# Edge aggregation regrouped to one 64-column window per unit, with accumulation and node-stage scheduling moved earlier

A Trainium2 kernel in raw Bass, reviewed for correctness before it was run.

## The reference

~~~python
import numpy as np
import jax
import jax.numpy as jnp
def _softmax(x, axis=-1):
    return jax.nn.softmax(x, axis=axis)
def _gelu(x):
    return jax.nn.gelu(x, approximate=True)
def _silu(x):
    return jax.nn.silu(x)
def _sigmoid(x):
    return jax.nn.sigmoid(x)
def _layernorm(x, axis=-1, eps=1e-05):
    m = jnp.mean(x, axis=axis, keepdims=True)
    v = jnp.var(x, axis=axis, keepdims=True)
    return (x - m) / jnp.sqrt(v + eps)
def _scatter_add(tgt, idx, src, axis=0):
    return tgt.at[idx].add(src)
def _segment_sum(src, seg, n):
    return jax.ops.segment_sum(src, seg, n)
kernel_name = 'mk_gnn_resnorm_d2_gnn_r8_2f79fb'
def setup_inputs(seed: int=0):
    np.random.seed(seed)
    _w = jnp.asarray
    def _rec_inputs():
        import jax
        import jax.numpy as jnp
        _gk = jax.random.key(seed)
        x = -0.0001006 + 1 * jax.random.normal(jax.random.fold_in(_gk, 1), (6250, 96), jnp.float32)
        _s = jax.random.randint(jax.random.fold_in(_gk, 2), (50000,), 0, 6250, jnp.int32)
        _d = jax.random.randint(jax.random.fold_in(_gk, 3), (50000,), 0, 6250, jnp.int32)
        _loop = jnp.arange(6250, dtype=jnp.int32)
        src = jnp.concatenate([_s, _d, _loop])
        dst = jnp.concatenate([_d, _s, _loop])
        _o = jnp.argsort(dst, stable=True)
        src = src[_o]
        dst = dst[_o]
        edge_attr_96 = -4.21973e-06 + 0.0999841 * jax.random.normal(jax.random.fold_in(_gk, 12), (106250, 96), jnp.float32)
        return (x, src, dst, edge_attr_96)
    x, src, dst, edge_attr_96 = _rec_inputs()
    def _L0_gnn_setup():
        import jax, jax.numpy as jnp
        import numpy as np
        N_NODES = 6250
        N_EDGES = 100000
        HID = 96
        def _gelu(x):
            return jax.nn.gelu(x, approximate=False)
        key = jax.random.key(seed)
        ks = jax.random.split(key, 12)
        s = 1.0 / np.sqrt(HID)
        return {'x_feat': jax.random.normal(ks[0], (N_NODES, HID), jnp.float32), 'bases': jax.random.normal(ks[1], (N_EDGES, HID), jnp.float32) * 0.1, 'W_pre': jax.random.normal(ks[2], (HID, HID), jnp.float32) * s, 'b_pre': jax.random.normal(ks[3], (HID,), jnp.float32) * s, 'W1': jax.random.normal(ks[4], (HID, HID), jnp.float32) * s, 'b1': jax.random.normal(ks[5], (HID,), jnp.float32) * s, 'W2': jax.random.normal(ks[6], (HID, HID), jnp.float32) * s, 'b2': jax.random.normal(ks[7], (HID,), jnp.float32) * s, 'src': jax.random.randint(ks[8], (N_EDGES,), 0, N_NODES, jnp.int32), 'dst': jax.random.randint(ks[9], (N_EDGES,), 0, N_NODES, jnp.int32)}
    _L0_gnn_all = _L0_gnn_setup()
    _L0_gnn_in = {k: v for k, v in _L0_gnn_all.items() if k in ('W_pre', 'b_pre', 'W1', 'b1', 'W2', 'b2')}
    del _L0_gnn_all
    def _L1_gnn_setup():
        import jax, jax.numpy as jnp
        import numpy as np
        N_NODES = 6250
        N_EDGES = 100000
        D_IN = 96
        D_OUT = 96
        key = jax.random.key(seed)
        k1, k2, k3, k4, k5, k6 = jax.random.split(key, 6)
        x = jax.random.normal(k1, (N_NODES, D_IN), dtype=jnp.float32)
        edge_index = jax.random.randint(k2, (2, N_EDGES), 0, N_NODES, dtype=jnp.int32)
        W_lin = jax.random.normal(k3, (D_OUT, D_IN), dtype=jnp.float32) * 0.1
        b_lin = jax.random.normal(k4, (D_OUT,), dtype=jnp.float32) * 0.1
        W_root = jax.random.normal(k5, (D_OUT, D_IN), dtype=jnp.float32) * 0.1
        b_root = jax.random.normal(k6, (D_OUT,), dtype=jnp.float32) * 0.1
        return {'x': x, 'edge_index': edge_index, 'W_lin': W_lin, 'b_lin': b_lin, 'W_root': W_root, 'b_root': b_root}
    _L1_gnn_all = _L1_gnn_setup()
    _L1_gnn_in = {k: v for k, v in _L1_gnn_all.items() if k in ('W_lin', 'b_lin', 'W_root', 'b_root')}
    del _L1_gnn_all
    return {'x': x, 'src': src, 'dst': dst, 'edge_attr_96': edge_attr_96, 'L0_gnn_W_pre': _L0_gnn_in['W_pre'], 'L0_gnn_b_pre': _L0_gnn_in['b_pre'], 'L0_gnn_W1': _L0_gnn_in['W1'], 'L0_gnn_b1': _L0_gnn_in['b1'], 'L0_gnn_W2': _L0_gnn_in['W2'], 'L0_gnn_b2': _L0_gnn_in['b2'], 'L1_gnn_W_lin': _L1_gnn_in['W_lin'], 'L1_gnn_b_lin': _L1_gnn_in['b_lin'], 'L1_gnn_W_root': _L1_gnn_in['W_root'], 'L1_gnn_b_root': _L1_gnn_in['b_root']}
def reference(x, src, dst, edge_attr_96, L0_gnn_W_pre, L0_gnn_b_pre, L0_gnn_W1, L0_gnn_b1, L0_gnn_W2, L0_gnn_b2, L1_gnn_W_lin, L1_gnn_b_lin, L1_gnn_W_root, L1_gnn_b_root):
    import jax
    import jax.numpy as jnp
    def _L0_gnn_ref(x_feat, bases, W_pre, b_pre, W1, b1, W2, b2, src, dst):
        import jax, jax.numpy as jnp
        import numpy as np
        N_NODES = 6250
        N_EDGES = 100000
        HID = 96
        def _gelu(x):
            return jax.nn.gelu(x, approximate=False)
        n = x_feat.shape[0]
        h = _gelu(x_feat @ W_pre + b_pre)
        msg = h[src] * bases
        aggr = jax.ops.segment_sum(msg, dst, num_segments=n)
        x = x_feat + aggr
        y = _gelu(_gelu(x @ W1 + b1) @ W2 + b2)
        return x + y
    def _L1_gnn_ref(x, edge_index, W_lin, b_lin, W_root, b_root):
        import jax, jax.numpy as jnp
        import numpy as np
        N_NODES = 6250
        N_EDGES = 100000
        D_IN = 96
        D_OUT = 96
        src, dst = (edge_index[0], edge_index[1])
        n = x.shape[0]
        deg = jax.ops.segment_sum(jnp.ones(src.shape[0], dtype=x.dtype), dst, num_segments=n)
        dinv = jax.lax.rsqrt(jnp.maximum(deg, 1.0))
        norm = dinv[src] * dinv[dst]
        h = x @ W_lin.T + b_lin
        msgs = h[src] * norm[:, None]
        agg = jax.ops.segment_sum(msgs, dst, num_segments=n)
        out = agg + x @ W_root.T + b_root
        return jax.nn.relu(out)
    edge_index = jnp.stack([src, dst])
    x = _layernorm(x + _L0_gnn_ref(x, edge_attr_96, L0_gnn_W_pre, L0_gnn_b_pre, L0_gnn_W1, L0_gnn_b1, L0_gnn_W2, L0_gnn_b2, src, dst), axis=-1)
    x = _layernorm(x + _L1_gnn_ref(x, edge_index, L1_gnn_W_lin, L1_gnn_b_lin, L1_gnn_W_root, L1_gnn_b_root), axis=-1)
    return x
_drawn_inputs = setup_inputs
def setup_inputs(seed=0):
    import zlib
    import numpy as np
    out = dict(_drawn_inputs(seed))
    spreads = {}
    factors = {'L0_gnn_b_pre': 3.805}
    for name, (base, spread) in spreads.items():
        noise = np.random.default_rng([zlib.crc32(name.encode()), seed]).standard_normal(out[name].shape)
        drawn = base * np.exp(spread * noise) if base else spread * noise
        out[name] = jnp.asarray(drawn.astype(out[name].dtype))
    for name, factor in factors.items():
        out[name] = (out[name] * factor).astype(out[name].dtype)
    return out
~~~

## The kernel before

This version passed the check below.

Parts that the change does not touch are left out, as marked.

~~~python
from contextlib import ExitStack
import concourse.bass as bass
from concourse import mybir
F32 = mybir.dt.float32
BF16 = mybir.dt.bfloat16
I32 = mybir.dt.int32
ALU = mybir.AluOpType
ACT = mybir.ActivationFunctionType
AX = mybir.AxisListType
P = 128
N_NODES, D = 6250, 96
N_EDGES = 106250
EPS = 1e-5
UT = 5
GU = 3
BODY_TILES = N_EDGES // P
REM = N_EDGES - BODY_TILES * P
UNITS = BODY_TILES // UT
TAILS = [P] * (BODY_TILES - UNITS * UT) + [REM]
ALL_UNITS = UNITS + 1
COLS = BODY_TILES + 1
WIDE = 52
GROUPS = WIDE + UNITS - WIDE * GU
GT = GU * UT
WIDE_COLS = WIDE * GT
LAST_COL = (UNITS - 1) * UT
WIN = 128
NARROW = 64
WINDOWS = -(-N_NODES // WIN)
GS, ES, MS = 8, 4, 5
EARLY = 5
EARLY_TILES = EARLY * UT
ROWS_AT = 12
CT = 4
CN = CT * P
NT = -(-N_NODES // P)
NP = NT * P
REST = N_NODES - (NT - 1) * P
WHOLE = tuple(range(0, NT, CT)) + (NT,)
FINE = (0,) + tuple(range(3, NT - 5, CT)) + (NT - 4, NT - 2, NT)
CHUNKS = len(WHOLE) - 1
CUTS = len(FINE) - 1
BATCHES = -(-EARLY_TILES // CT)
XT_AT = (0, 1, 4, 8, CHUNKS)
PHASES = (16, 8)
RATE, RATE_LAST = 1.25, (1.5, 2, 3, 3, 5, 8)
TWO_FROM = 8
LATER = 2
ZS = 5
BY_VECTOR = 2
WD = 5
NW = N_NODES // WD
PAIRS = NW // 2
PK = -(-PAIRS // P)
WK = 2 * PK
KC = NT * WD
BP = 4
BUILDS = -(-PAIRS // BP)
GW = 25
GD = GW * WD
STORES = N_NODES // GD
DN = 2 * GD
SPANS = N_NODES // DN
PS = 8
SPLIT = 12
UPPER = N_NODES - SPLIT * DN
FLAG_AT = 1
BUILD_AT = 3
BUILD_STEP = 0.65
CREDIT = (11.0, 14.0)
LEAST = ((124, 8), (ALL_UNITS - 12, 4), (ALL_UNITS, 2))
SETS = (0, 5, 10, 15, 20, 25, 30, 35, 40, 45, 48, 50)
FINALS = len(SETS) - 1
ROWS = (slice(0, GD // 16 * 16), slice(GD // 16 * 16, GD))
EAGER = 5
EAGER_SPANS = SETS[EAGER] // 2
LOADED = (0, 1, 2, 3, 7, 4, 5, 6)
LOAD_AT, LOAD_STEP = 116, 4
assert REM > 0 and UT * D <= 512 and EARLY <= GS and NW * WD == N_NODES
assert NT % CT == 1 and len(TAILS) == 1 and SETS[-1] == STORES and STORES % 2 == 0 and STORES * GD == N_NODES
assert UNITS % 2 == 0
assert CUTS - 1 == next(c for c in range(CUTS) if FINE[c] == NT - 2) and FINE[CUTS - 2] == NT - 4
def needed(c):
    part = min(FINE[c + 1] * P, N_NODES) / N_NODES
    edges = N_EDGES * part + 4.4 * (N_EDGES * part * (1 - part)) ** 0.5 + 20
    units = min(-(-int(edges) // (P * UT)), UNITS)
    return GROUPS if c == CUTS - 1 else group_of(units - 1) + 1
def group_of(u):
    return min(u // GU if u < WIDE * GU else WIDE + u - WIDE * GU, GROUPS - 1)
def by_bank(u):
    return u % 2 == 0
def reach(g):
    return WIN if g < WIDE else NARROW
def first_unit(g):
    return g * GU if g < WIDE else WIDE * GU + g - WIDE
def last_unit(g):
    return UNITS if g == GROUPS - 1 else first_unit(g + 1) - 1
def sizes(u):
    return [P] * UT if u < UNITS else TAILS
def tiles_of_cut(c):
    return FINE[c + 1] - FINE[c]
def last_pair_of(k):
    return (k * GW + GW - 1) // 2
def span_end(e):
    return DN * e + DN
def span_chunk(e):
    return next(c for c in range(CUTS) if FINE[c + 1] * P >= span_end(e))
def phases_of(c):
    return [p for p in range(PHASES[0]) if c < TWO_FROM or p not in (3, 14, 15)]
def schedule():
    order, pieces, runs = [], [], []
    added = [min(last_unit(g) + LATER, ALL_UNITS) for g in range(GROUPS)]
    steps = {u: [] for u in range(ALL_UNITS)}
    at = 0
    for c in range(CUTS - 1):
        at = max(at, added[needed(c) - 1] + 1)
        rate = RATE if c < CUTS - 7 else RATE_LAST[c - (CUTS - 7)]
        phases = phases_of(c)
        for i, p in enumerate(phases):
            steps[min(at + int(i / rate), UNITS)].append((p, c))
        at = at + int((len(phases) - 1) / rate) + 1
    known, summed, apart = 0, [0] * SPANS, [None] * SPANS
    stored = [ALL_UNITS] * STORES
    built = BUILD_AT + int((BUILDS - 1) * BUILD_STEP)
    open_run, waiting, credit = [], [], 0.0
    def upto(e):
        return min(known, CUTS - 2 if e < EAGER_SPANS else CUTS - 1)
    def begin(e):
        to = upto(e)
        is_apart = span_chunk(e) >= known
        takes = None if is_apart else apart[e]
        apart[e] = len(runs) if is_apart else None
        runs.append([e, None, is_apart, takes])
        return [(e, c, len(runs) - 1, c == summed[e], c == to - 1) for c in range(summed[e], to)]
    def emit_piece(u):
        e, c, r, first, last = open_run.pop(0)
        order.append(("piece", len(pieces)))
        pieces.append((e, c, r, first, last))
        runs[r][1] = len(pieces) - 1
        summed[e] = c + 1
        if last:
            waiting.append((u, r))
    def pick(u, least):
        best, most = None, least - 1
        for e in range(SPANS):
            ready = span_chunk(e) < known or e >= SPLIT
            if ready and stored[2 * e + 1] + 4 <= u:
                gain = FINE[upto(e)] - FINE[summed[e]]
                if gain > most:
                    best, most = e, gain
        return best
    def flush(u):
        while waiting and waiting[0][0] < u:
            order.append(("dense", waiting.pop(0)[1]))
    def next_piece(u, least):
        if not open_run:
            e = pick(u, least)
            if e is not None:
                while len(waiting) > 2:
                    order.append(("dense", waiting.pop(0)[1]))
                open_run.extend(begin(e))
        if open_run:
            emit_piece(min(u, UNITS))
    order += [("meta", 0), ("edges", 0)]
    for u in range(ALL_UNITS):
        order.append(("unit", u))
        if u >= ALL_UNITS - GS:
            order.append(("back", u - (ALL_UNITS - GS)))
        if u == FLAG_AT:
            order.append(("flag", 0))
        order += [("add", g) for g in range(GROUPS) if added[g] == u]
        flush(u)
        order += [("store", k) for k in range(STORES) if stored[k] == u]
        if u >= LOAD_AT and (u - LOAD_AT) % LOAD_STEP == 0 and (u - LOAD_AT) // LOAD_STEP < len(LOADED):
            order.append(("load", LOADED[(u - LOAD_AT) // LOAD_STEP]))
        credit += CREDIT[u > built]
        pairs = []
        for j in range(BUILDS):
            if BUILD_AT + int(j * BUILD_STEP) == u:
                order.append(("build", j))
                pairs += range(j * BP, min(j * BP + BP, PAIRS))
        slots = max(len(pairs), 2 * CT)
        for i in range(slots):
            for k, (p, c) in enumerate(steps[u]):
                if k * slots // len(steps[u]) == i:
                    order.append(("step0", p, c))
                    if p == phases_of(c)[-1]:
                        known = c + 1
            if i == 2 and u < UNITS and by_bank(u + 1):
                order.append(("edges", u + 1))
            if i < len(pairs):
# ... lines 192 to 195 left out
            if credit >= CT:
                was = len(pieces)
                if open_run or not (waiting and u <= built + 1):
                    next_piece(u, next(n for until, n in LEAST if u < until))
                if len(pieces) > was:
# ... lines 201 to 227 left out
def build(nc, x, xT_in, src, dst, first, tile_first, tile_rows, edge, edge_tail, W_pre, b_pre, W1, b1, W2, b2,
          WlinT, b_lin, WrootT, b_root, out):
    with ExitStack() as ctx:
        def sb(name, shape, dt=F32):
            return ctx.enter_context(nc.sbuf_tensor(name, shape, dt))
        def sem(name):
            return ctx.enter_context(nc.semaphore(name))
        def sems(name):
            return [sem(name + "_r0"), sem(name + "_r1")]
        table = [nc.dram_tensor("table_h", (NP, D), F32).ap(),
                 nc.dram_tensor("table_t", (NP, D), F32).ap()]
        x2_hbm = nc.dram_tensor("x2_hbm", (NP, D), F32).ap()
        counts_hbm = nc.dram_tensor("counts_hbm", (STORES, P, NT * GD), BF16).ap()
# ... lines 241 to 325 left out
        def bank(name, shape):
            return ctx.enter_context(nc.psum_tensor(name, shape, F32))
# ... lines 328 to 477 left out
        def back(c):
            return gath[0:GD, place_of(c) * UT:place_of(c) * UT + tiles_in(c, SETS)]
        def by_rows(tab, c):
            return tab[set_nodes(c), :].rearrange("(t p) d -> p t d", p=GD)
        def by_vector(c):
            return c >= FINALS - BY_VECTOR
        def of_its_kind(n, c):
            return n // FINALS * BY_VECTOR + c - (FINALS - BY_VECTOR) if by_vector(c) else \
                n // FINALS * (FINALS - BY_VECTOR) + c
        def set_bank(c):
            return (bank_q[0], bank_q[1], edges_ps, seg, seg_odd, bank_a, bank_b)[c % 7]
        def group_sum(g):
            return (seg, seg_odd)[g % 2][0:D + 1, 0:reach(g)]
        def turned_set(c):
            return set_bank(c)[0:GD, 0:tiles_in(c, SETS) * (D + 1)].rearrange("p (t d) -> p t d", d=D + 1)
        def per_node(v, tiles):
            return v.unsqueeze(2).to_broadcast([P, tiles, D])
        def gathers_before(u):
            return sum(16 * len(sizes(v)) for v in range(EARLY, u + 1) if v % GS == u % GS)
        def edges_landed(u):
            return sum(16 * (1 if v < UNITS else len(TAILS)) for v in range(u + 1) if v % ES == u % ES)
        def batch(b):
            return range(b * CT, min((b + 1) * CT, EARLY_TILES))
        def second_bank(c):
            return bank_b if c >= TWO_FROM else bank_a
        def pair_bank(m):
            return (bank_q[0], bank_b)[m % 2]
        def pairs_in(j):
            return min(BP, PAIRS - j * BP)
        def slot_tiles(u):
            s = u % GS
# ... lines 509 to 516 left out
        def _(sp):
# ... lines 518 to 521 left out
            sp.wait_ge(s_pad, 1)
            sp.dma_start(dsts[:, 0:COLS - 1], dst[0]).then_inc(s_dst, 16)
            sp.dma_start(base[:], first.partition_broadcast(P)).then_inc(s_dst, 16)
            sp.dma_start(dsts[0:REM, COLS - 1:COLS], dst[1]).then_inc(s_dst, 16)
            sp.dma_start(srcs[:, EARLY_TILES:COLS - 1], src[0][:, EARLY_TILES:]).then_inc(s_src, 16)
            sp.dma_start(srcs[0:REM, COLS - 1:COLS], src[1]).then_inc(s_src, 16)
            def load_edges(u):
                s = u % ES
# ... lines 530 to 644 left out
            with sp.If_ne(flag_reg, 0):
                with sp.Fori(0, UNITS) as g:
                    sp.wait_ge(s_lmsg, g + 1)
                    sp.dma_start(edg[:, 0].rearrange("p j d -> p (j d)"),
                                 edge[bass.ds(g * P, P), :]).then_inc(s_ledge, 16)
                sp.wait_ge(s_lmsg, UNITS + 1)
                for j, k in enumerate(TAILS):
                    sp.dma_start(edg[0:k, 0, j, :], edge_tail[j * P:j * P + k, :]
# ... lines 653 to 660 left out
        def _(pool):
# ... lines 662 to 696 left out
            def mean_and_var(n, c):
# ... lines 698 to 707 left out
                pool.wait_ge(s_mean[1], k * 2 + 2)
                pool.tensor_scalar(q, q, D / 4.0, None, ALU.mult).then_inc(s_sum, 1)
                pool.tensor_tensor(m, even, odd, ALU.add)
                pool.wait_ge(s_sum, k + 1)
# ... lines 712 to 715 left out
            with pool.If_ne(flag_reg, 0):
                for r in range(2):
                    if r == 1:
                        pool.wait_ge(s_shipped, 16 * CUTS)
                    with pool.Fori(0, UNITS) as g:
                        pool.wait_ge(s_lidx[r], g + 1)
                        pool.sem_inc(s_go, 1)
                        for j in range(UT):
# ... lines 724 to 726 left out
                            ).then_inc(s_lgath[r], 16)
                    pool.wait_ge(s_lidx[r], UNITS + 1)
                    for j, k in enumerate(TAILS):
                        pool.indirect_dma_start(
# ... lines 731 to 736 left out
        def _(act):
            act.dma_start(srcs[:, 0:EARLY_TILES], src[0][:, 0:EARLY_TILES]).then_inc(s_src_early, 16)
            act.dma_start(w_pre[D:D + 1, :], b_pre).then_inc(s_wpre, 16)
            act.dma_start(firsts, tile_first.partition_broadcast(P)).then_inc(s_first, 16)
            for c in range(CHUNKS):
                act.wait_ge(s_hmm, c + 1)
# ... lines 743 to 843 left out
            with act.If_ne(flag_reg, 0):
                for r in range(2):
                    with act.Fori(0, UNITS) as g:
                        act.wait_ge(s_ladd[r], g * WINDOWS + 1)
                        act.copy(slot_idx[:], srcs[:, bass.ds(g * UT, UT)]).then_inc(s_lidx[r], 1)
                    act.wait_ge(s_ladd[r], UNITS * WINDOWS + 1)
                    act.copy(slot_idx[:, 0:len(TAILS)], srcs[:, UNITS * UT:COLS]).then_inc(s_lidx[r], 1)
                    (again_0, again_1)[r]((step_0, step_1)[r])
        def general_dve(dve, r, rows):
# ... lines 853 to 858 left out
            def general_unit(g, ks):
                tiles = len(ks)
                dve.wait_ge(s_ladd[r], g * WINDOWS + 1)
                dve.tensor_copy(dst_f[:, 0:tiles], dsts[:, bass.ds(g * UT, tiles)]).then_inc(s_ldst[r], 1)
                if r == 0:
                    dve.wait_ge(s_lgath[0], g * (16 * UT) + 16 * tiles)
# ... lines 865 to 870 left out
                    else:
                        dve.tensor_tensor(msg[:, 0, 0:tiles, 0:D], gath[:, 0:tiles],
                                          edg[:, 0, 0:tiles], ALU.mult).then_inc(s_lmsg, 1)
                with dve.Fori(0, WINDOWS) as w:
                    dve.wait_ge(s_ldst[r], g + 1)
# ... lines 876 to 886 left out
                    dve.tensor_tensor(sumT[0:rows, bass.ds(w * WIN, WIN)],
                                      sumT[0:rows, bass.ds(w * WIN, WIN)],
                                      seg[0:rows, 0:WIN], ALU.add).then_inc(s_ladd[r], 1)
            with dve.Fori(0, UNITS) as g:
                general_unit(g, sizes(0))
            general_unit(UNITS, TAILS)
            dve.wait_ge(s_ladd[r], ALL_UNITS * WINDOWS + 1)
        def node_stage_0(dve, p, n, c):
            tiles = tiles_in(c)
            rows, mean_0, spread_0 = z[:, 0, 0:tiles], mean[:, 0, 0:tiles], spread[:, 0, 0:tiles]
            if p == 0:
                if n < CUTS:
                    dve.wait_ge(s_add, needed(c))
                dve.wait_ge(s_xc, x_count(n))
                if n > 0:
# ... lines 902 to 912 left out
            if p == 7:
# ... lines 914 to 928 left out
                dve.scalar_tensor_tensor(out=q, in0=g, scalar=0.25, in1=g, op0=ALU.mult, op1=ALU.mult)
                dve.tensor_scalar(spread_0, spread_0, 1.0 / D, EPS, ALU.mult, ALU.add).then_inc(s_mean[0], 1)
                dve.wait_ge(s_mean[0], n * 4 + 2)
                dve.tensor_tensor(spread_0, spread_0, q, ALU.add).then_inc(s_mean[0], 1)
                dve.wait_ge(s_mean[0], n * 4 + 3)
                dve.reciprocal(by_spread[:, 0:tiles], spread_0).then_inc(s_mean[0], 1)
                dve.wait_ge(s_mean[0], n * 4 + 4)
                dve.tensor_tensor(spread_0, by_spread[:, 0:tiles], degs[:, 0:tiles], ALU.mult).then_inc(s_var[0], 1)
            if p == 9:
                dve.wait_ge(s_sqrt[0], n + 1)
# ... lines 939 to 943 left out
            if p == 13:
# ... lines 945 to 951 left out
                dve.tensor_tensor(t, by_tile(bank_a, tiles), by_node, ALU.mult)
                dve.tensor_tensor(high, by_tile(bank_a, tiles), by_node, ALU.mult).then_inc(s_t, 1)
                dve.wait_ge(s_t, n + 1)
                dve.tensor_tensor(rest, t, high, ALU.subtract)
                dve.tensor_tensor(middle, t, high, ALU.subtract).then_inc(s_t1, 1)
                dve.wait_ge(s_t1, n + 1)
                dve.tensor_tensor(low, rest, middle, ALU.subtract).then_inc(s_parts, 1)
            if p == phases_of(c)[-1]:
                dve.wait_ge(s_rmm, n + 1)
# ... lines 961 to 964 left out
        def node_stage_1(dve, p, n, c):
# ... lines 966 to 996 left out
            if p == 5:
# ... lines 998 to 1000 left out
                dve.scalar_tensor_tensor(out=shift[0:GD, s, 0:tiles], in0=mean[0:GD, s, 0:tiles], scalar=-0.5,
                                         in1=inv[0:GD, s, 0:tiles], op0=ALU.mult, op1=ALU.mult).then_inc(s_shift, 1)
            if p == 6 and by_vector(c):
                dve.wait_ge(s_shift, n + 1)
# ... lines 1005 to 1009 left out
        def _(dve):
# ... lines 1011 to 1014 left out
            for q in range(4):
                dve.memset(xT[D:D + 1, XT_AT[q] * CN:min(XT_AT[q + 1] * CN, NP)], 1.0).then_inc(s_ones, 1)
            dve.memset(msg[:, :, :, D:D + 1], 1.0)
            dve.memset(xTc[D:D + 1, :], 1.0)
# ... lines 1019 to 1023 left out
            twice_bf = twice.bitcast(BF16).rearrange("p (k w) -> p k w", w=2)
            dve.tensor_copy(twice_bf[:, 0:P], iota[:, 0:P].unsqueeze(2).to_broadcast([P, P, 2]))
            dve.tensor_copy(twice_bf[:, P:], iota[:, 1:1 + KC].unsqueeze(2).to_broadcast([P, KC, 2])
                            ).then_inc(s_twice, 1)
            dve.wait_ge(s_twice, 1)
            dve.tensor_copy(counters[:, WIN:WIN + P + KC], twice).then_inc(s_init, 1)
            dve.wait_ge(s_first, 16)
            for k in range(PK):
                last = dve.tensor_scalar(below[:, k * COLS:(k + 1) * COLS], firsts, thr[:, 2 * k:2 * k + 1], 0.0,
                                         ALU.is_lt, ALU.add, accum_out=tiles_below[:, k:k + 1])
            last.then_inc(s_below, 1)
            dve.wait_ge(s_below, 1)
            dve.tensor_scalar(widx[:], tiles_below[:], -1.0, 0.0, ALU.add, ALU.max).then_inc(s_widx, 1)
            taken_at = [0] + [needed(c) for c in range(CUTS)]
            for c in range(CUTS):
                if taken_at[c + 1] > taken_at[c]:
                    dve.memset(taken[:, taken_at[c]:taken_at[c + 1]], float(P * FINE[c]))
            dve.memset(sumT[:], 0.0).then_inc(s_zero, 1)
            dve.wait_ge(s_dst, 3 * 16)
            dve.memset(rel[:], 0.0).then_inc(s_rel, 1)
            dve.wait_ge(s_rel, 1)
            dve.tensor_tensor(
                rel[:, 0:WIDE_COLS].rearrange("p (g j) -> p g j", j=GT),
                dsts[:, 0:WIDE_COLS].rearrange("p (g j) -> p g j", j=GT),
                base[:, 0:WIDE].unsqueeze(2).to_broadcast([P, WIDE, GT]),
                ALU.subtract)
            dve.tensor_tensor(
                rel[:, WIDE_COLS:COLS - 1].rearrange("p (g j) -> p g j", j=UT),
                dsts[:, WIDE_COLS:COLS - 1].rearrange("p (g j) -> p g j", j=UT),
                base[:, WIDE:GROUPS].unsqueeze(2).to_broadcast([P, GROUPS - WIDE, UT]),
                ALU.subtract)
            dve.tensor_tensor(rel[0:REM, COLS - 1:COLS], dsts[0:REM, COLS - 1:COLS],
                              base[0:REM, GROUPS - 1:GROUPS], ALU.subtract)
            dve.tensor_tensor(taken[:], taken[:], base[:], ALU.subtract).then_inc(s_rel, 1)
            dve.wait_ge(s_rel, 2)
            dve.tensor_reduce(extent[:, 0:1], rel[:, 0:WIDE_COLS], AX.X, ALU.max)
            dve.tensor_reduce(extent[:, 6:7], rel[:, WIDE_COLS:COLS], AX.X, ALU.max)
            dve.tensor_reduce(extent[:, 1:2], rel[:], AX.X, ALU.min)
            dve.tensor_reduce(extent[:, 5:6], taken[:], AX.X, ALU.max).then_inc(s_ext, 1)
            dve.wait_ge(s_ext, 1)
            dve.tensor_scalar(extent[:, 7:8], extent[:, 6:7], float(WIN - NARROW), None, ALU.add)
            dve.tensor_scalar(extent[:, 4:5], extent[:, 1:2], -1.0, None, ALU.mult).then_inc(s_ext, 1)
            dve.wait_ge(s_ext, 2)
            dve.tensor_tensor(extent[:, 0:1], extent[:, 0:1], extent[:, 7:8], ALU.max).then_inc(s_ext, 1)
            dve.wait_ge(s_ext, 3)
            dve.tensor_scalar(extent[:, 3:4], extent[:, 0:1], -float(WIN - 1), None, ALU.add).then_inc(s_ext, 1)
            dve.wait_ge(s_zero, 1)
            dve.wait_ge(s_init, 1)
            def unit(u):
                s = u % MS
                if u >= MS:
                    dve.wait_ge(s_seg, group_of(u - MS) + 1)
                w = reach(group_of(u))
                if u < UNITS:
                    dve.tensor_tensor(
                        onehot[:, s, :, 0:w], iota_ps[:, 0:w].unsqueeze(1).to_broadcast([P, UT, w]),
                        rel[:, u * UT:(u + 1) * UT].unsqueeze(2).to_broadcast([P, UT, w]),
                        ALU.is_equal).then_inc(s_oh, 1)
                else:
                    for j, k in enumerate(TAILS):
                        t = u * UT + j
                        last = dve.tensor_tensor(onehot[0:k, s, j, 0:w], iota_ps[0:k, 0:w],
                                                 rel[0:k, t:t + 1].to_broadcast([k, w]), ALU.is_equal)
                    last.then_inc(s_oh, 1)
                if by_bank(u):
# ... lines 1089 to 1095 left out
                else:
                    dve.wait_ge(s_gath[u % GS], gathers_before(u))
                if u < UNITS:
                    dve.tensor_tensor(
                        msg[:, s, :, 0:D], gath[:, slot_tiles(u), :], edges, ALU.mult).then_inc(s_msg, 1)
                else:
                    for j, k in enumerate(TAILS):
                        last = dve.tensor_tensor(msg[0:k, s, j, 0:D], gath[0:k, u % GS * UT + j, :],
                                                 edges[0:k, j, :], ALU.mult)
                    last.then_inc(s_msg, 1)
            def add(g):
                b = dve.value_load(base[0:1, g:g + 1], min_val=0, max_val=N_NODES - 1)
                dve.wait_ge(s_seg, g + 1)
                if g > 0:
                    dve.wait_ge(s_add, g)
                if before(("add", g), "dense") > 0:
                    dve.wait_ge(s_dense, before(("add", g), "dense"))
                if before(("add", g), "step0", 0) > 0:
                    dve.wait_ge(s_x1, before(("add", g), "step0", 0))
                if rooted_before(("add", g)) > 0:
                    dve.wait_ge(s_base, rooted_before(("add", g)))
                w = reach(g)
                dve.tensor_tensor(sumT[:, bass.ds(b, w)], sumT[:, bass.ds(b, w)],
                                  group_sum(g), ALU.add).then_inc(s_add, 1)
            def merge_windows():
                in_order = iter(range(1, 20))
                def wait():
                    dve.wait_ge(s_merge, next(in_order))
                def by_pair(t):
                    return t.rearrange("p (k w) e -> p k w e", w=2)
                def twice_each(t):
                    return t.unsqueeze(2).to_broadcast([P, PK, 2, P])
                def second(t):
                    return by_pair(t)[:, :, 1]
                dst_a, src_a, dst_b, src_b_rows, dst_c, src_c = (wrow[:, :, q, :] for q in range(6))
                starts = thr[:].unsqueeze(2).to_broadcast([P, WK, P])
                dve.wait_ge(s_wrow, 16 * PK)
                dve.tensor_tensor(by_pair(sel), twice_each(dst_a), by_pair(starts), ALU.is_lt)
                dve.tensor_tensor(is_next, dst_b, second(starts), ALU.is_lt)
                dve.tensor_tensor(more_d, dst_b, dst_a, ALU.subtract)
                dve.tensor_tensor(more_s, src_b_rows, src_a, ALU.subtract)
                dve.tensor_tensor(next_d, dst_c, dst_b, ALU.subtract)
                dve.tensor_tensor(next_s, src_c, src_b_rows, ALU.subtract).then_inc(s_merge, 1)
                wait()
                dve.tensor_tensor(by_pair(step_d), twice_each(more_d), by_pair(sel), ALU.mult)
                dve.tensor_tensor(by_pair(step_s), twice_each(more_s), by_pair(sel), ALU.mult)
                dve.tensor_tensor(next_d, next_d, is_next, ALU.mult)
                dve.tensor_tensor(next_s, next_s, is_next, ALU.mult).then_inc(s_merge, 1)
                wait()
                dve.tensor_tensor(second(step_d), second(step_d), next_d, ALU.add)
# ... lines 1146 to 1149 left out
                wait()
                dve.tensor_tensor(step_d, step_d, starts, ALU.subtract)
                dve.tensor_scalar(blk_i, src_i, 7, None, ALU.arith_shift_right)
                dve.tensor_scalar(src_b, src_i, P - 1, None, ALU.bitwise_and).then_inc(s_merge, 1)
                wait()
                dve.tensor_scalar(valid, step_d, float(WD), None, ALU.is_lt)
                dve.scalar_tensor_tensor(out=key, in0=blk_i, scalar=float(WD), in1=step_d, op0=ALU.mult, op1=ALU.add)
                dve.tensor_copy(src_bf, src_b).then_inc(s_merge, 1)
                wait()
                dve.scalar_tensor_tensor(out=valid, in0=step_d, scalar=0.0, in1=valid, op0=ALU.is_ge, op1=ALU.mult
                                         ).then_inc(s_merge, 1)
                wait()
                dve.scalar_tensor_tensor(out=key, in0=key, scalar=1.0, in1=valid, op0=ALU.add, op1=ALU.mult)
                dve.tensor_reduce(extent[:, 2:3], valid, AX.XY, ALU.add).then_inc(s_merge, 1)
            def judge():
                dve.wait_ge(s_extT, 1)
                dve.tensor_reduce(worst[:, 0:1], bank_a[0:1, 0:3 * P], AX.X, ALU.max)
                dve.tensor_reduce(worst[:, 1:2], bank_a[0:1, 3 * P:4 * P], AX.X, ALU.add).then_inc(s_ext, 1)
                dve.wait_ge(s_ext, 5)
                dve.tensor_scalar(worst[:, 2:3], worst[:, 1:2], -1.0, float(N_EDGES), ALU.mult, ALU.add
                                  ).then_inc(s_ext, 1)
                dve.wait_ge(s_ext, 6)
                dve.tensor_tensor(worst[:, 3:4], worst[:, 0:1], worst[:, 2:3], ALU.max).then_inc(s_ext, 1)
                dve.wait_ge(s_ext, 7)
                dve.tensor_scalar(flag[:], worst[:, 3:4], 0.0, None, ALU.is_gt).then_inc(s_flag, 1)
            def build_hots(j):
                n, w = pairs_in(j), j * BP * 2
                keys, blocks = (kb[:, q * WK * P + w:q * WK * P + w + 2 * n].rearrange("p (i w) -> p i w", w=2)
                                for q in range(2))
                if j == 0:
                    dve.wait_ge(s_kb, 5)
                if j >= 2:
                    dve.wait_ge(s_pair, (j - 1) * BP)
                dve.tensor_tensor(hot_b(j)[:, 0:n], iota_b.unsqueeze(1).to_broadcast([P, n, P, 2]),
                                  blocks.unsqueeze(2).to_broadcast([P, n, P, 2]), ALU.is_equal)
                dve.tensor_tensor(hot_k(j)[:, 0:n], iota_k.unsqueeze(1).to_broadcast([P, n, KC, 2]),
                                  keys.unsqueeze(2).to_broadcast([P, n, KC, 2]), ALU.is_equal).then_inc(s_hots, 1)
            def dense(r):
                e, q, is_apart, takes = runs[r]
                run_sum = sums(r)[0:D, 0:DN]
                high = upper[:, (e - SPLIT) * DN:(e - SPLIT) * DN + DN] if e >= SPLIT else None
                if is_apart:
                    total = high
# ... lines 1193 to 1198 left out
                if takes is not None:
                    dve.tensor_tensor(total, total, high, ALU.add).then_inc(s_taken, 1)
                    dve.wait_ge(s_taken, sum(1 for v in runs[:r + 1] if v[3] is not None))
                dve.wait_ge(s_used, q + 1)
                if is_apart and not any(v[0] == e and v[2] for v in runs[:r]):
# ... lines 1204 to 1232 left out
        def _(pe):
# ... lines 1234 to 1263 left out
                    last.then_inc(s_xrows_turned, 1)
                if b > 0:
                    c = CHUNKS + b - 1
                    if b == BATCHES:
                        hold(s_xrows_kept, b)
                    pe.wait_ge(s_h, c - 1)
                    product((bank_b, bank_q[0])[c % 2], (x2T, y1)[(b - 1) % 2], w_pre, len(batch(b - 1))
                            ).then_inc(s_hmm, 1)
            pe.wait_ge(s_w, 8 * 16)
            pe.wait_ge(s_init, 1)
            def unit(u):
                g = group_of(u)
                if u == first_unit(g) and g >= 2 and order.index(("add", g - 2)) > order.index(("unit", u)):
                    hold(s_add, g - 1)
                pe.wait_ge(s_msg, u + 1)
                n = len(sizes(u))
                for j, k in enumerate(sizes(u)):
                    last = pe.matmul(group_sum(g), msg[0:k, u % MS, j, :],
                                     onehot[0:k, u % MS, j, 0:reach(g)],
                                     start=(u == first_unit(g) and j == 0),
                                     stop=(u == last_unit(g) and j == n - 1))
                if u == last_unit(g):
                    last.then_inc(s_seg, 1)
            def turn_windows():
                hold(s_h, CHUNKS + BATCHES)
                pe.wait_ge(s_merge, 8)
                banks = (bank_q[0], bank_q[1], edges_ps, bank_a, bank_b)
                for i in range(2 * WK):
                    last = pe.transpose(banks[i // 4][:, i % 4 * P:(i % 4 + 1) * P],
                                        (key, src_bf)[i // WK][:, i % WK, :], ident[:])
                    if i % 4 == 3:
                        last.then_inc(s_turned, 1)
                hold(s_kb, 4)
                pe.wait_ge(s_ext, 4)
                for q, col in enumerate((3, 4, 5, 2)):
                    last = pe.transpose(bank_a[0:1, q * P:(q + 1) * P], extent[:, col:col + 1], ident[:])
                last.then_inc(s_extT, 1)
            def count_pair(m):
                j, i = m // BP, m % BP
                if i == 0:
                    hold(s_hots, j + 1)
                if m < 2:
                    pe.wait_ge(s_kb, (1, 5)[m])
                else:
                    pe.wait_ge(s_kept, m - 1)
                for w in range(2):
# ... lines 1310 to 1312 left out
            def begin_run(r):
                if run_before(r) is not None:
                    hold(s_dense, run_before(r) + 1)
                elif bank_of(r) == 1:
# ... lines 1317 to 1433 left out
            with pe.If_ne(flag_reg, 0):
                for r in range(2):
                    rows = (D + 1, D)[r]
                    def general_unit(g, ks, r=r, rows=rows):
                        tiles = len(ks)
                        with pe.Fori(0, WINDOWS) as w:
# ... lines 1440 to 1449 left out
                            last.then_inc(s_lseg[r], 1)
                    with pe.Fori(0, UNITS) as g:
                        general_unit(g, sizes(0))
                    general_unit(UNITS, TAILS)
                    (again_0, again_1)[r]((step_0, step_1)[r])
def kernel(**inputs):
# ... lines 1456 to 1459 left out
    def edge_columns(e):
        body = e[:BODY_TILES * P].reshape(BODY_TILES, P).T
        return body, e[BODY_TILES * P:].reshape(REM, 1)
    def padded_tiles(e, fill):
        return np.concatenate([e, np.full((COLS + 2) * P - N_EDGES, fill, e.dtype)]).reshape(COLS + 2, P)
    src_body, src_tail = edge_columns(a["src"])
    dst_body, dst_tail = edge_columns(a["dst"])
    dst_rows, src_rows = padded_tiles(a["dst"], 2 * N_NODES), padded_tiles(a["src"], 0)
    edge_body = a["edge_attr_96"][:UNITS * UT * P].reshape(UNITS, UT, P, D).transpose(0, 2, 1, 3)
    arrays = {
        "x": a["x"], "xT": a["x"].T,
        "src_body": src_body, "src_tail": src_tail, "dst_body": dst_body, "dst_tail": dst_tail,
        "first": a["dst"][[first_unit(g) * UT * P for g in range(GROUPS)]], "tile_first": a["dst"][::P],
        "tile_rows": np.concatenate([rows[t:COLS + t] for t in range(3) for rows in (dst_rows, src_rows)], axis=1),
        "edge": edge_body.reshape(UNITS * P, UT * D), "edge_tail": a["edge_attr_96"][UNITS * UT * P:],
        "W_pre": a["L0_gnn_W_pre"], "b_pre": a["L0_gnn_b_pre"].reshape(1, D),
        "W1": a["L0_gnn_W1"], "b1": a["L0_gnn_b1"].reshape(D, 1),
        "W2": a["L0_gnn_W2"], "b2": a["L0_gnn_b2"].reshape(1, D),
        "WlinT": a["L1_gnn_W_lin"].T, "b_lin": a["L1_gnn_b_lin"].reshape(1, D),
        "WrootT": a["L1_gnn_W_root"].T, "b_root": a["L1_gnn_b_root"].reshape(1, D),
    }
    arrays = {k: np.ascontiguousarray(v) for k, v in arrays.items()}
    nc = bacc.Bacc("TRN2", target_bir_lowering=False, num_devices=1)
    d = {k: nc.dram_tensor(f"in_{k}", v.shape, mybir.dt.from_np(v.dtype), kind="ExternalInput").ap()
         for k, v in arrays.items()}
    out = nc.dram_tensor("out_y", (N_NODES, D), F32, kind="ExternalOutput").ap()
    build(nc, d["x"], d["xT"], (d["src_body"], d["src_tail"]), (d["dst_body"], d["dst_tail"]),
          d["first"], d["tile_first"], d["tile_rows"], d["edge"], d["edge_tail"], d["W_pre"], d["b_pre"],
          d["W1"], d["b1"], d["W2"], d["b2"],
          d["WlinT"], d["b_lin"], d["WrootT"], d["b_root"], out)
# ... lines 1490 to 1492 left out
~~~

## The change

The change drops the wide groups of three units with 128-column windows and makes every unit its own group with a 64-column window, the tail unit joining the last group. The one-hot build and the aggregation matmul each handle half the columns for most units. Each group's add into `sumT` now comes just before the unit that reuses its PSUM bank, so the PE needs no separate wait on it and node stages can start a unit sooner. The validity check shrinks to one maximum over `rel`, with the `s_ext` counts renumbered to match.

~~~diff
--- before.py
+++ after.py
@@ -11,19 +11,15 @@
 N_NODES, D = 6250, 96
 N_EDGES = 106250
 EPS = 1e-5
 UT = 5
-GU = 3
 BODY_TILES = N_EDGES // P
 REM = N_EDGES - BODY_TILES * P
 UNITS = BODY_TILES // UT
 TAILS = [P] * (BODY_TILES - UNITS * UT) + [REM]
 ALL_UNITS = UNITS + 1
 COLS = BODY_TILES + 1
-WIDE = 52
-GROUPS = WIDE + UNITS - WIDE * GU
-GT = GU * UT
-WIDE_COLS = WIDE * GT
+GROUPS = UNITS
 LAST_COL = (UNITS - 1) * UT
 WIN = 128
 NARROW = 64
 WINDOWS = -(-N_NODES // WIN)
@@ -85,17 +81,13 @@
     edges = N_EDGES * part + 4.4 * (N_EDGES * part * (1 - part)) ** 0.5 + 20
     units = min(-(-int(edges) // (P * UT)), UNITS)
     return GROUPS if c == CUTS - 1 else group_of(units - 1) + 1
 def group_of(u):
-    return min(u // GU if u < WIDE * GU else WIDE + u - WIDE * GU, GROUPS - 1)
+    return min(u, GROUPS - 1)
 def by_bank(u):
     return u % 2 == 0
-def reach(g):
-    return WIN if g < WIDE else NARROW
-def first_unit(g):
-    return g * GU if g < WIDE else WIDE * GU + g - WIDE
 def last_unit(g):
-    return UNITS if g == GROUPS - 1 else first_unit(g + 1) - 1
+    return UNITS if g == GROUPS - 1 else g
 def sizes(u):
     return [P] * UT if u < UNITS else TAILS
 def tiles_of_cut(c):
     return FINE[c + 1] - FINE[c]
@@ -112,9 +104,9 @@
     added = [min(last_unit(g) + LATER, ALL_UNITS) for g in range(GROUPS)]
     steps = {u: [] for u in range(ALL_UNITS)}
     at = 0
     for c in range(CUTS - 1):
-        at = max(at, added[needed(c) - 1] + 1)
+        at = max(at, added[needed(c) - 1])
         rate = RATE if c < CUTS - 7 else RATE_LAST[c - (CUTS - 7)]
         phases = phases_of(c)
         for i, p in enumerate(phases):
             steps[min(at + int(i / rate), UNITS)].append((p, c))
@@ -162,14 +154,14 @@
         if open_run:
             emit_piece(min(u, UNITS))
     order += [("meta", 0), ("edges", 0)]
     for u in range(ALL_UNITS):
+        order += [("add", g) for g in range(GROUPS) if added[g] == u]
         order.append(("unit", u))
         if u >= ALL_UNITS - GS:
             order.append(("back", u - (ALL_UNITS - GS)))
         if u == FLAG_AT:
             order.append(("flag", 0))
-        order += [("add", g) for g in range(GROUPS) if added[g] == u]
         flush(u)
         order += [("store", k) for k in range(STORES) if stored[k] == u]
         if u >= LOAD_AT and (u - LOAD_AT) % LOAD_STEP == 0 and (u - LOAD_AT) // LOAD_STEP < len(LOADED):
             order.append(("load", LOADED[(u - LOAD_AT) // LOAD_STEP]))
@@ -486,9 +478,9 @@
                 n // FINALS * (FINALS - BY_VECTOR) + c
         def set_bank(c):
             return (bank_q[0], bank_q[1], edges_ps, seg, seg_odd, bank_a, bank_b)[c % 7]
         def group_sum(g):
-            return (seg, seg_odd)[g % 2][0:D + 1, 0:reach(g)]
+            return (seg, seg_odd)[g % 2][0:D + 1, 0:NARROW]
         def turned_set(c):
             return set_bank(c)[0:GD, 0:tiles_in(c, SETS) * (D + 1)].rearrange("p (t d) -> p t d", d=D + 1)
         def per_node(v, tiles):
             return v.unsqueeze(2).to_broadcast([P, tiles, D])
@@ -1042,39 +1034,29 @@
             dve.wait_ge(s_dst, 3 * 16)
             dve.memset(rel[:], 0.0).then_inc(s_rel, 1)
             dve.wait_ge(s_rel, 1)
             dve.tensor_tensor(
-                rel[:, 0:WIDE_COLS].rearrange("p (g j) -> p g j", j=GT),
-                dsts[:, 0:WIDE_COLS].rearrange("p (g j) -> p g j", j=GT),
-                base[:, 0:WIDE].unsqueeze(2).to_broadcast([P, WIDE, GT]),
-                ALU.subtract)
-            dve.tensor_tensor(
-                rel[:, WIDE_COLS:COLS - 1].rearrange("p (g j) -> p g j", j=UT),
-                dsts[:, WIDE_COLS:COLS - 1].rearrange("p (g j) -> p g j", j=UT),
-                base[:, WIDE:GROUPS].unsqueeze(2).to_broadcast([P, GROUPS - WIDE, UT]),
+                rel[:, 0:COLS - 1].rearrange("p (g j) -> p g j", j=UT),
+                dsts[:, 0:COLS - 1].rearrange("p (g j) -> p g j", j=UT),
+                base[:].unsqueeze(2).to_broadcast([P, GROUPS, UT]),
                 ALU.subtract)
             dve.tensor_tensor(rel[0:REM, COLS - 1:COLS], dsts[0:REM, COLS - 1:COLS],
                               base[0:REM, GROUPS - 1:GROUPS], ALU.subtract)
             dve.tensor_tensor(taken[:], taken[:], base[:], ALU.subtract).then_inc(s_rel, 1)
             dve.wait_ge(s_rel, 2)
-            dve.tensor_reduce(extent[:, 0:1], rel[:, 0:WIDE_COLS], AX.X, ALU.max)
-            dve.tensor_reduce(extent[:, 6:7], rel[:, WIDE_COLS:COLS], AX.X, ALU.max)
+            dve.tensor_reduce(extent[:, 0:1], rel[:], AX.X, ALU.max)
             dve.tensor_reduce(extent[:, 1:2], rel[:], AX.X, ALU.min)
             dve.tensor_reduce(extent[:, 5:6], taken[:], AX.X, ALU.max).then_inc(s_ext, 1)
             dve.wait_ge(s_ext, 1)
-            dve.tensor_scalar(extent[:, 7:8], extent[:, 6:7], float(WIN - NARROW), None, ALU.add)
-            dve.tensor_scalar(extent[:, 4:5], extent[:, 1:2], -1.0, None, ALU.mult).then_inc(s_ext, 1)
-            dve.wait_ge(s_ext, 2)
-            dve.tensor_tensor(extent[:, 0:1], extent[:, 0:1], extent[:, 7:8], ALU.max).then_inc(s_ext, 1)
-            dve.wait_ge(s_ext, 3)
-            dve.tensor_scalar(extent[:, 3:4], extent[:, 0:1], -float(WIN - 1), None, ALU.add).then_inc(s_ext, 1)
+            dve.tensor_scalar(extent[:, 4:5], extent[:, 1:2], -1.0, None, ALU.mult)
+            dve.tensor_scalar(extent[:, 3:4], extent[:, 0:1], -float(NARROW - 1), None, ALU.add).then_inc(s_ext, 1)
             dve.wait_ge(s_zero, 1)
             dve.wait_ge(s_init, 1)
             def unit(u):
                 s = u % MS
                 if u >= MS:
                     dve.wait_ge(s_seg, group_of(u - MS) + 1)
-                w = reach(group_of(u))
+                w = NARROW
                 if u < UNITS:
                     dve.tensor_tensor(
                         onehot[:, s, :, 0:w], iota_ps[:, 0:w].unsqueeze(1).to_broadcast([P, UT, w]),
                         rel[:, u * UT:(u + 1) * UT].unsqueeze(2).to_broadcast([P, UT, w]),
@@ -1113,9 +1095,9 @@
                 if before(("add", g), "step0", 0) > 0:
                     dve.wait_ge(s_x1, before(("add", g), "step0", 0))
                 if rooted_before(("add", g)) > 0:
                     dve.wait_ge(s_base, rooted_before(("add", g)))
-                w = reach(g)
+                w = NARROW
                 dve.tensor_tensor(sumT[:, bass.ds(b, w)], sumT[:, bass.ds(b, w)],
                                   group_sum(g), ALU.add).then_inc(s_add, 1)
             def merge_windows():
                 in_order = iter(range(1, 20))
@@ -1164,14 +1146,14 @@
             def judge():
                 dve.wait_ge(s_extT, 1)
                 dve.tensor_reduce(worst[:, 0:1], bank_a[0:1, 0:3 * P], AX.X, ALU.max)
                 dve.tensor_reduce(worst[:, 1:2], bank_a[0:1, 3 * P:4 * P], AX.X, ALU.add).then_inc(s_ext, 1)
-                dve.wait_ge(s_ext, 5)
+                dve.wait_ge(s_ext, 3)
                 dve.tensor_scalar(worst[:, 2:3], worst[:, 1:2], -1.0, float(N_EDGES), ALU.mult, ALU.add
                                   ).then_inc(s_ext, 1)
-                dve.wait_ge(s_ext, 6)
+                dve.wait_ge(s_ext, 4)
                 dve.tensor_tensor(worst[:, 3:4], worst[:, 0:1], worst[:, 2:3], ALU.max).then_inc(s_ext, 1)
-                dve.wait_ge(s_ext, 7)
+                dve.wait_ge(s_ext, 5)
                 dve.tensor_scalar(flag[:], worst[:, 3:4], 0.0, None, ALU.is_gt).then_inc(s_flag, 1)
             def build_hots(j):
                 n, w = pairs_in(j), j * BP * 2
                 keys, blocks = (kb[:, q * WK * P + w:q * WK * P + w + 2 * n].rearrange("p (i w) -> p i w", w=2)
@@ -1272,16 +1254,16 @@
             pe.wait_ge(s_w, 8 * 16)
             pe.wait_ge(s_init, 1)
             def unit(u):
                 g = group_of(u)
-                if u == first_unit(g) and g >= 2 and order.index(("add", g - 2)) > order.index(("unit", u)):
+                if u == g and g >= 2 and order.index(("add", g - 2)) > order.index(("unit", u)):
                     hold(s_add, g - 1)
                 pe.wait_ge(s_msg, u + 1)
                 n = len(sizes(u))
                 for j, k in enumerate(sizes(u)):
                     last = pe.matmul(group_sum(g), msg[0:k, u % MS, j, :],
-                                     onehot[0:k, u % MS, j, 0:reach(g)],
-                                     start=(u == first_unit(g) and j == 0),
+                                     onehot[0:k, u % MS, j, 0:NARROW],
+                                     start=(u == g and j == 0),
                                      stop=(u == last_unit(g) and j == n - 1))
                 if u == last_unit(g):
                     last.then_inc(s_seg, 1)
             def turn_windows():
@@ -1293,9 +1275,9 @@
                                         (key, src_bf)[i // WK][:, i % WK, :], ident[:])
                     if i % 4 == 3:
                         last.then_inc(s_turned, 1)
                 hold(s_kb, 4)
-                pe.wait_ge(s_ext, 4)
+                pe.wait_ge(s_ext, 2)
                 for q, col in enumerate((3, 4, 5, 2)):
                     last = pe.transpose(bank_a[0:1, q * P:(q + 1) * P], extent[:, col:col + 1], ident[:])
                 last.then_inc(s_extT, 1)
             def count_pair(m):
@@ -1468,9 +1450,9 @@
     edge_body = a["edge_attr_96"][:UNITS * UT * P].reshape(UNITS, UT, P, D).transpose(0, 2, 1, 3)
     arrays = {
         "x": a["x"], "xT": a["x"].T,
         "src_body": src_body, "src_tail": src_tail, "dst_body": dst_body, "dst_tail": dst_tail,
-        "first": a["dst"][[first_unit(g) * UT * P for g in range(GROUPS)]], "tile_first": a["dst"][::P],
+        "first": a["dst"][:UNITS * UT * P:UT * P], "tile_first": a["dst"][::P],
         "tile_rows": np.concatenate([rows[t:COLS + t] for t in range(3) for rows in (dst_rows, src_rows)], axis=1),
         "edge": edge_body.reshape(UNITS * P, UT * D), "edge_tail": a["edge_attr_96"][UNITS * UT * P:],
         "W_pre": a["L0_gnn_W_pre"], "b_pre": a["L0_gnn_b_pre"].reshape(1, D),
         "W1": a["L0_gnn_W1"], "b1": a["L0_gnn_b1"].reshape(D, 1),
~~~

## The check

The check is the build for the chip, then a run in the instruction-level simulator with its race detector on. The run must end, and the outputs must be finite and agree with the reference within bounds. The ways it can end:

A. it passes
B. a data race: two accesses to the same memory (SBUF, PSUM or DRAM) that nothing orders, a PSUM bank conflict among them
C. a semaphore race: a wait that different increments can meet, or an increment or clear that is not ordered with a wait and can change what the wait sees
D. deadlock or hang: instructions wait on each other for ever, whether the build finds the cycle, the simulator stops, or the run times out
E. NaN or inf turns up in an output or on the way
F. wrong values: finite, but they differ from the reference by more than the check allows
G. a read of memory that was never written or still holds another tile's data, or an access out of bounds
H. the build refuses the kernel: no space, an operand or instruction that the hardware rules do not allow, or a check of the builder such as low-precision accumulation
I. the chip stops the program with an error

## The review, before the run

**Sizes.** BODY_TILES is 830, UNITS 166, COLS 831, the tail is 10 edges, and GROUPS becomes 166. `a["dst"][:UNITS * UT * P:UT * P]` gives 106240/640 = 166 entries. `rel[:, 0:COLS - 1]` splits into 166 × 5, matching `base[:]` broadcast to `[P, GROUPS, UT]`. The tail column subtracts base 165, and `group_of(166)` is 165.

**PSUM banks `seg` and `seg_odd`.** Unit u starts group u in bank u % 2, which DVE read in add(u-2). Now `added[g]` is g+2 and the add is emitted ahead of `("unit", u)`. The test `order.index(("add", g - 2)) > order.index(("unit", u))` is therefore never true, and the `s_add` hold disappears.

The remaining order is add(u-2), then msg(u) on DVE, then `pe.wait_ge(s_msg, u + 1)`. DVE is in-order, and the kernel already lets the last increment of several DVE instructions cover the earlier ones. The old wide groups used this same path: add(0) sat at u=4 and unit 6 had no hold. This is safe.

**Tail accumulation.** Unit 165 starts `seg_odd`. Unit 166 has `u == g` false, so it accumulates, and `last_unit(165)` is 166, which carries the stop and the `s_seg` increment. add(164) reads the other bank. `added[165]` is 167, past the loop, exactly as the old last group's was. The unshown epilogue already had to emit that add.

**Deadlock.** add(u-2) needs `s_seg` u-1, so PE must finish unit u-2. That unit needs only msg(u-2), which DVE issued two units earlier. The slot waits at `u >= MS` ask for `s_seg` u-4, which is also behind. No cycle appears.

**`onehot` and `msg` reuse.** MS is 5, and the wait on `group_of(u - MS) + 1` now names exactly the unit that last used the slot. The matmul reads only `0:NARROW`, the columns just written.

**`sumT`.** add(g) still waits `s_add` g, so overlapping windows are serial. Step 0 of a cut still waits `s_add, needed(c)`. Dropping the `+ 1` is sound because the add at u precedes the steps at u. For cut 0, needed is 11, added[10] is 12, and the step starts at 12. For cut 12, needed is 161 and the start is 162. Cut 8 cannot start before 122, after the builds end at 104, so `bank_b` is still free by then.

**`s_ext`.** The three reductions end at 1 and the two scalars at 2, where the PE waits. `judge` then makes 3, 4 and 5, and waits for each. Columns 3, 4 and 5 are written before that, and column 2 is covered by `s_merge` 8. Columns 6 and 7 are no longer read. The shown waits agree.

**Window width.** 640 edges at about 17 per node cover about 38 nodes. Reaching 64 would be more than ten standard deviations out. The `taken` test keeps its 4.4-sigma margin before rounding up to a unit. A violation would raise the flag and select the general path.

**Bounds and numerics.** `bass.ds(b, 64)` is narrower than the windows already legal. Matmul and add dtypes are unchanged. Only the fp32 summation grouping differs.

**Least trust.** Two things cannot be closed from the shown text. `base` and `taken` presumably scale with GROUPS: 104 more columns of 4 bytes each, about 832 bytes more per partition. The Trainium skill's SBUF page leaves about 208 KiB usable, and this kernel looks heavily packed. Also, the schedule of steps, pieces and dense runs shifts by a unit or more. Its waits come from `order` through `before` and `rooted_before`, so they should follow, but some consumers are not shown. A leftover use of `reach` or `first_unit` there would also stop the build.

Chances: A 67%, B 7%, C 1%, D 6%, E 1%, F 4%, G 2%, H 11%, I 1%.

Forecast: A

## The result

The version passed the check. It also gave the right result on a Trainium2 chip.

## Why

**PSUM bank reuse.** Unit u starts group u in bank u % 2, whose previous contents, those of group u-2, are read by add(u-2). `added` gives u for that group, and the changed `schedule()` emits the adds ahead of `("unit", u)`.

The test `order.index(("add", g - 2)) > order.index(("unit", u))` is therefore false, and the PE takes no `s_add` hold. What orders the two is `pe.wait_ge(s_msg, u + 1)`. DVE raises that count from the message multiply of unit u, which comes after add(u-2) in its stream.

The earlier version already used this path. Its group 2 began at unit 6, add(0) was emitted at unit 4, and no hold was taken. The simulator's race detector accepted both versions.

A nearby slip would be LATER = 0 together with the new position. DVE would then meet `dve.wait_ge(s_seg, g + 1)` for group u before issuing the message of unit u. The PE would meet its `s_msg` wait for that same message before raising `s_seg`, so neither could move (not run). With LATER = 2, the `s_seg` wait of add(u-2) asks for unit u-2, whose message DVE issued two units earlier.

**The tail.** Unit 166 falls in group 165 through `min(u, GROUPS - 1)`. `start=(u == g and j == 0)` is false there, so its ten edges add to the sums of unit 165. `last_unit(165)` is 166, so the stop and the single `s_seg` increment come after both units. On a chip, writing `start=(j == 0)` would have overwritten the sums of unit 165 and given wrong values (not run).

**Slot reuse.** `onehot` and `msg` have MS = 5 slots. `dve.wait_ge(s_seg, group_of(u - MS) + 1)` names unit u-5, which last used the slot. For unit 166 it asks for 162 of the 166 increments.

**`s_ext`.** The reductions raise it to 1 and the two scalars to 2, where the PE now waits. `judge` raises it to 3, 4 and 5 and waits for each.

Leaving the PE at `pe.wait_ge(s_ext, 4)` would have hung. The PE meets that wait before the transposes that raise `s_extT`. DVE meets `dve.wait_ge(s_extT, 1)` before any further `s_ext` increment (not run).

**The window test.** Every group now reaches 64 columns, and the bound became `-float(NARROW - 1)`. The earlier version added WIN - NARROW to the narrow maximum before subtracting WIN - 1, which gives the same bound. A bound left at WIN - 1 would let an edge 64 to 127 columns out drop silently, since its one-hot row is zero. At about 17 edges per node, 640 edges cover about 38 nodes, so these inputs would probably not expose that slip (not run).

**Step 0 one unit earlier.** Dropping `+ 1` still leaves step 0 behind the adds it waits for, because the adds of a unit precede its steps in `order`, and phase 0 still waits `s_add, needed(c)`. The adds already preceded the steps before the change.

**Not settled.** The build shows that the buffers fit, but not by how much. The waits on `s_dense`, `s_x1` and `s_base` inside `add` depend on helpers and increments not fully visible here. No output shows whether the flag stayed zero. The general path is expected to be idle, in which case these runs say nothing about it.

## On a chip

A simulator pass leaves open whether the in-order completion of DVE, on which the bank hand-over now rests for every group from the third on, holds in real timing; the Trainium skill's PSUM page says an overlapping access to one bank and quadrant raises an error and can corrupt data. That the kernel's order is enough rests on the code and on the one chip run, which gave the right result.

## The review in hindsight

The forecast was right. The deciding step was the bank argument: "The remaining order is add(u-2), then msg(u) on DVE, then `pe.wait_ge(s_msg, u + 1)`". It noticed that the explicit hold vanishes, found the order that replaces it, and found the earlier version's unit 6 relying on the same path. The tail and the `s_ext` recount were worked through with numbers that hold.

One real gap is in the deadlock paragraph. "add(u-2) needs `s_seg` u-1" treats that as the add's only wait on other work, while `add` also waits on `s_add`, `s_dense`, `s_x1` and `s_base`. The `s_add` wait is handled under `sumT`, but the last three are covered only by the later remark that waits built from `before` and `rooted_before` should follow the new order. "No cycle appears" was therefore stated more firmly than the trace allowed.

The space worry was sized at 832 bytes on the presumption that `base` and `taken` scale with GROUPS. It was a fair reserve, and the build closed it.

## What to carry to other kernels

When a change makes an explicit wait disappear, name the order that takes its place and check what it rests on, another semaphore or in-order completion on one engine; that an earlier version relied on it is support, not proof. When steps are removed from a counted chain, recount every increment and every wait on every engine, since a stale wait can close a cycle. When an operation moves ahead of another in one engine's stream, check that nothing it waits for depends on the work now behind it. When a window narrows, check that the bound that guards it narrows too, because ordinary inputs may never test it.
